# A change to a kernel

A Trainium2 kernel in raw Bass. Each change is traced through the code before it is run; then its result is given, and at the end why.

## The inputs

From the reference program:

~~~python
kernel_name = 'mk_adj_preln_d1_adj_r2_b2a7dd'
_drawn_inputs = setup_inputs
def setup_inputs(seed: int=0):
    np.random.seed(seed)
    _w = jnp.asarray
    def _rec_inputs():
        import jax
        import jax.numpy as jnp
        _gk = jax.random.key(seed)
        x = 7.22e-05 + 1 * jax.random.normal(jax.random.fold_in(_gk, 1), (4096, 512), jnp.float32)
        _a = jax.random.bernoulli(jax.random.fold_in(_gk, 2), 0.00195312, (4096, 4096))
        _a = jnp.logical_or(_a, jnp.swapaxes(_a, -1, -2))
        _a = jnp.logical_or(_a, jnp.eye(4096, dtype=bool))
        _af = _a.astype(jnp.float32)
        adj = _af
        return (x, adj)
    x, adj = _rec_inputs()
    def _L0_gnn_setup():
        import jax, jax.numpy as jnp
        import numpy as np
        N = 4096
        D = 512
        key = jax.random.key(seed)
        ks = jax.random.split(key, 13)
        w_scale = 1.0 / np.sqrt(D)
        inp = {'query': jax.random.normal(ks[0], (N, D), dtype=jnp.float32), 'key': jax.random.normal(ks[1], (N, D), dtype=jnp.float32), 'value': jax.random.normal(ks[2], (N, D), dtype=jnp.float32), 'adj_matrix': jax.random.randint(ks[3], (N, N), 0, 2).astype(jnp.float32), 'Wq': jax.random.normal(ks[4], (D, D), dtype=jnp.float32) * w_scale, 'bq': jax.random.normal(ks[5], (D,), dtype=jnp.float32) * 0.01, 'Wk': jax.random.normal(ks[6], (D, D), dtype=jnp.float32) * w_scale, 'bk': jax.random.normal(ks[7], (D,), dtype=jnp.float32) * 0.01, 'Wv': jax.random.normal(ks[8], (D, D), dtype=jnp.float32) * w_scale, 'bv': jax.random.normal(ks[9], (D,), dtype=jnp.float32) * 0.01, 'Wm': jax.random.normal(ks[10], (D, D), dtype=jnp.float32) * w_scale, 'bm': jax.random.normal(ks[11], (D,), dtype=jnp.float32) * 0.01}
        return inp
    _L0_gnn_all = _L0_gnn_setup()
    _L0_gnn_in = {k: v for k, v in _L0_gnn_all.items() if k in ('key', 'value', 'Wq', 'bq', 'Wk', 'bk', 'Wv', 'bv', 'Wm', 'bm')}
    del _L0_gnn_all
    return {'x': x, 'adj': adj, 'L0_gnn_key': _L0_gnn_in['key'], 'L0_gnn_value': _L0_gnn_in['value'], 'L0_gnn_Wq': _L0_gnn_in['Wq'], 'L0_gnn_bq': _L0_gnn_in['bq'], 'L0_gnn_Wk': _L0_gnn_in['Wk'], 'L0_gnn_bk': _L0_gnn_in['bk'], 'L0_gnn_Wv': _L0_gnn_in['Wv'], 'L0_gnn_bv': _L0_gnn_in['bv'], 'L0_gnn_Wm': _L0_gnn_in['Wm'], 'L0_gnn_bm': _L0_gnn_in['bm']}
def setup_inputs(seed=0):
    import zlib
    import numpy as np
    out = dict(_drawn_inputs(seed))
    spreads = {}
    factors = {'L0_gnn_bq': 64.0, 'L0_gnn_bk': 64.0, 'L0_gnn_bv': 6.089, 'L0_gnn_bm': 5.69}
    for name, (base, spread) in spreads.items():
        noise = np.random.default_rng([zlib.crc32(name.encode()), seed]).standard_normal(out[name].shape)
        drawn = base * np.exp(spread * noise) if base else spread * noise
        out[name] = jnp.asarray(drawn.astype(out[name].dtype))
    for name, factor in factors.items():
        out[name] = (out[name] * factor).astype(out[name].dtype)
    return out
~~~

## The kernel

This version passes the check below. Parts that the changes do not touch are left out, as marked.

~~~python
import concourse.bass as bass
from concourse import mybir
from contextlib import ExitStack
def adjacency_attention(nc, x, adj, key, value, Wq, bq, Wk, bk, Wv, bv, Wm, bm, out):
    fp32 = mybir.dt.float32
    fp16 = mybir.dt.float16
    bf16 = mybir.dt.bfloat16
    i32 = mybir.dt.int32
    ALU = mybir.AluOpType
    ACT = mybir.ActivationFunctionType
    X = mybir.AxisListType.X
    P = 128
    N, D = x.shape
    M = key.shape[0]
    ND = D // P
    CW = 512
    GW = 2 * CW
    G = M // GW
    PAIRS = 4
    BLK = 2 * PAIRS
# ... lines 21 to 26 left out
    OPS = 7
    HALF = D // 2
    EPS = 1e-5
    ROOT = float(N) ** 0.5
    TOP = 8192.0
    TOPQ = 4096.0
    PSCALE = 16384.0
# ... lines 34 to 36 left out
    ORDER = [1, 2, 5, 6, 3, 7, 4]
    Q_OP = {1: 0, 2: 1, 3: 6, 4: 2, 5: 3, 6: 4, 7: 5}
    K_OP = {1: 0, 2: 1, 3: 2, 4: 6, 5: 3, 6: 4, 7: 5}
# ... lines 40 to 42 left out
    with ctx:
        def sb(name, shape, dt=fp32):
            return ctx.enter_context(nc.sbuf_tensor(name, shape, dt))
        def sem(name):
            return ctx.enter_context(nc.semaphore(name))
        Kb = sb("Kb", [P, OPS, 4, 2, 2, P], fp16)
# ... lines 49 to 53 left out
        A_sb = sb("A_sb", [P, 2, ND, D], fp16)
        B_sb = sb("B_sb", [P, 2, ND, D], fp16)
        adjb = sb("adjb", [P, 2, GW])
        pT = sb("pT", [P, 4, 2, 4, P], fp16)
# ... lines 58 to 60 left out
        obias = sb("obias", [P, D])
        wrow = sb("wrow", [P, D])
        xq = sb("xq", [P, 2, D])
        xr = sb("xr", [P, D])
        row = sb("row", [P, 2, D], fp16)
# ... lines 66 to 73 stand in the diff
        wmax = sb("wmax", [P, 4])
        gmax = sb("gmax", [1, 8])
        ast, bst = sb("ast", [P, 8]), sb("bst", [P, 8])
        kst, vst = sb("kst", [P, 8]), sb("vst", [P, 8])
        kq = sb("kq", [P, 2])
# ... lines 79 to 85 left out
        cvec = sb("cvec", [P, BLK, 3])
        qst = sb("qst", [P, BLK, 5])
# ... lines 88 to 94 stand in the diff
        kd = nc.dram_tensor("k_pieces", (G, OPS, P, 4 * CW), fp16, kind="Internal").ap()
        vd = nc.dram_tensor("v_chunks", (G * VC, P, 2 * D), fp16, kind="Internal").ap()
# ... lines 97 to 99 left out
        O = [bank("O0"), bank("O1")]
        Mb = [bank("M0"), bank("M1")]
# ... lines 102 to 108 stand in the diff
        vflat = Vb[:, :, :, :].rearrange("p v h d -> p (v h d)").bitcast(fp32)
        Wm_sb = vflat[:, 0:2048].rearrange("p (k d) -> p k d", k=ND)
        Wv_sb = vflat[:, 2048:4096].rearrange("p (k d) -> p k d", k=ND)
        WmT = pT[:, :, :, :, :].rearrange("p s h m n -> p (s h m n)").bitcast(fp32).rearrange("p (k d) -> p k d", k=ND)
# ... lines 113 to 119 stand in the diff
        zt = [Zb[:, t, :, :].rearrange("p i n -> p (i n)") for t in range(2)]
# ... lines 121 to 132 stand in the diff
        JOBS = [("Q", 0), ("Q", 1)]
        EARLY, END = {}, {}
        def add_job(where, it, job):
# ... lines 136 to 188 left out
        for it in range(LAST):
# ... lines 190 to 194 left out
        A_PREP = {k: a for a, (w, k) in enumerate(AUX) if w == "prep"}
# ... lines 196 to 198 left out
        m_in, wv_in, bm_in, b_in = sem("m_in"), sem("wv_in"), sem("bm_in"), sem("b_in")
        kt_in = [sem(f"kt_in{g}") for g in range(8)]
        vt_in = [sem(f"vt_in{g}") for g in range(8)]
# ... lines 202 to 215 left out
        kt_mm, kt_hi, kt_lo, comb0 = sem("kt_mm"), sem("kt_hi"), sem("kt_lo"), sem("comb0")
        ident_ready, reps_ready = sem("ident_ready"), sem("reps_ready")
        start_mm, start_hi, start_act, start_dve = sem("start_mm"), sem("start_hi"), sem("start_act"), sem("start_dve")
        w_rows = sem("w_rows")
        ksq_a, ksq_d, vsq_a, vsq_d = sem("ksq_a"), sem("ksq_d"), sem("vsq_a"), sem("vsq_d")
        part_max, gm_flat, gm_max, gm_root, gm_all = (sem("part_max"), sem("gm_flat"), sem("gm_max"),
                                                      sem("gm_root"), sem("gm_all"))
        a_small, b_small, k_small, v_small = sem("a_small"), sem("b_small"), sem("k_small"), sem("v_small")
# ... lines 224 to 236 left out
        def wait(eng, s, v):
            if v > 0:
                eng.wait_ge(s, v)
# ... lines 240 to 253 left out
        def _(sp):
# ... lines 255 to 281 left out
            def job_send(n, h):
                job = JOBS[n]
                lo, hi = (0, 3) if h == 0 else (3, 7)
# ... lines 285 to 292 stand in the diff
                o = K_OP[p]
# ... lines 294 to 296 left out
                sp.dma_start(Kb[:, o, :, :, :, :].rearrange("p s h c n -> p (s h c n)"), kd[1, o, :, :]).then_inc(k_in[o], 16)
# ... lines 298 to 317 left out
            def store(k):
                wait(sp, res, k + 1)
                wait(sp, stored[k % 2], 16 * (k // 2))
# ... lines 321 to 333 stand in the diff
            wqv, wkv = [w.rearrange("(p k) d -> p k d", k=ND) for w in (Wq, Wk)]
# ... lines 335 to 345 left out
            job_send(0, 0)
# ... lines 347 to 360 stand in the diff
                if it >= 2:
# ... lines 362 to 367 left out
                    job_send(EARLY[it - 1], 1)
# ... lines 369 to 376 stand in the diff
                    x2_load(out_block(it - 3, 1))
# ... lines 378 to 413 left out
# ... lines 414 to 430 stand in the diff
        def _(pool):
            pool.memset(mhalf[:, :], -0.5)
# ... lines 433 to 439 stand in the diff
            pool.wait_ge(ident_ready, 1)
            pool.affine_select(out=ident[:, :], in_=ident[:, :], compare_op=ALU.not_equal, fill=1.0,
# ... lines 442 to 560 left out
        def _(pe):
# ... lines 562 to 565 left out
            def project(a, weights):
                wait(pe, ho_in, 16 * (a + 1))
                if a >= 2:
                    what, k = AUX[a - 2]
                    if what == "prep":
                        pe.wait_ge(m_free, k + 1)
                    else:
                        pe.wait_ge(res, k + 1)
                if a >= BLK and what == "prep":
                    pe.wait_ge(kx_lo, NR * sum(len(jobs) for it, jobs in KJ_AT.items() if it < k - BLK + 5))
                for f in range(ND):
                    last = split_product(Mb[a % 2][:, :], [ho[:, a % 2, h, f, :] for h in range(2)],
                                         [weights[:, h, f, :] for h in range(2)], f == 0, f == ND - 1)
                last.then_inc(proj, 1)
            def flat_max(c0, cols, n):
                pe.wait_ge(part_max, n)
                for c in range(cols):
                    last = nc.tensor.matmul(XB[0:1, c * P:(c + 1) * P], c0[:, c:c + 1], ident[:, :], start=True, stop=True)
# ... lines 584 to 590 stand in the diff
                    last = nc.tensor.matmul(A_BANKS[s][:, :], Wq_sb[:, k, s * P:(s + 1) * P], Wk_sb[:, k, :],
                                            start=(k == 0), stop=(k == ND - 1))
                    if k == ND - 1:
                        last.then_inc(start_mm, 1)
# ... lines 595 to 610 left out
# ... lines 611 to 625 stand in the diff
                left = HALF if o in (1, 2) else 0
                if o >= 3:
# ... lines 628 to 669 stand in the diff
# ... lines 670 to 690 left out
            def product(n, p):
                o, phase = K_OP[p], n // PAIRS
                if n % PAIRS == 0:
                    if phase == 0:
                        pe.wait_ge(kt_lo, 2 * (ORDER.index(p) + 1))
                    else:
                        pe.wait_ge(k_in[o], 16 * phase)
# ... lines 698 to 703 stand in the diff
                elif p == 2:
# ... lines 705 to 719 left out
                last.then_inc(prod, 1)
            def values(n, c):
                i, j = c // VC, c % VC
# ... lines 723 to 728 stand in the diff
# ... lines 729 to 733 left out
# ... lines 734 to 747 stand in the diff
                        product(n, p)
                    for _ in range(AFTER[at]):
                        if is_unit(v):
                            values(v, c)
# ... lines 752 to 760 stand in the diff
                    if at == 3 and it > 1:
                        for k in THROUGH_AT.get(it, []):
                            project(A_PREP[k], A_sb)
                    if at == 5 and out_block(it - 3, 1) is not None:
                        project(A_OUT[out_block(it - 3, 1)], B_sb)
# ... lines 766 to 780 stand in the diff
        def _(act):
# ... lines 782 to 788 left out
            for g in range(8):
# ... lines 790 to 795 stand in the diff
# ... lines 796 to 803 left out
            def square_k(g):
                act.wait_ge(kt_in[g], 16)
                wait(act, ksq_a, K_BY_ACT.index(g))
                nc.scalar.activation(a_scrap, K_TILE[g], ACT.Square, accum_out=ksum[:, g:g + 1]).then_inc(ksq_a, 1)
# ... lines 808 to 816 stand in the diff
                job = JOBS[n]
                x0, x1 = job_rows(n)
                act.wait_ge(q_scaled, 2 * job[1] + 2)
                wait(act, j_out[0], 16 * n)
                if n >= PAIRS:
                    act.wait_ge(kj_out, 16 * NK)
                nc.scalar.activation(qh[:, 0:2, 0, :], x0.rearrange("p (o d) -> p o d", o=2), ACT.Copy).then_inc(j_hi, 1)
                nc.scalar.activation(qh[:, 2, 0, :], x1[:, HALF:D], ACT.Copy).then_inc(j_hi, 1)
                wait(act, j_out[1], 16 * n)
                act.wait_ge(comb, 4 * n + 4)
                nc.scalar.activation(qh[:, 3:7, 0, :], cs[:, :, :], ACT.Copy).then_inc(j_hi, 1)
            def key_high(at):
# ... lines 829 to 835 stand in the diff
# ... lines 836 to 839 left out
                nc.scalar.activation(kstage[:, o0:o1, 0, :, :].rearrange("p o c n -> p o (c n)"),
                                     kx_bank(m, k)[:, 0:(o1 - o0) * HALF].rearrange("p (o d) -> p o d", o=o1 - o0),
                                     ACT.Copy, scale=kst[:, 4:5]).then_inc(kx_hi, 1)
# ... lines 843 to 849 stand in the diff
            square_k(1)
            act.wait_ge(start_mm, 1)
            nc.scalar.activation(wrow[:, :], O[1][:, :], ACT.Copy, scale=1.0 / (ROOT * HS))
            nc.scalar.activation(cst[:, :], Mb[1][:, 0:1], ACT.Copy, scale=1.0 / ROOT).then_inc(w_rows, 1)
            square_k(2)
            act.wait_ge(a_small, 5)
            for s in range(ND):
# ... lines 857 to 862 stand in the diff
            square_k(3)
            square_k(4)
            relu(3)
# ... lines 866 to 876 stand in the diff
                    b = n // SPAN * BLK + 2 * (n % PAIRS) + i
                    act.dma_start(adjb[:, i, :], adj[b * P:(b + 1) * P, group(n) * GW:(group(n) + 1) * GW])\
                        .then_inc(adj_in[i], 16)
            kv = key.rearrange("(g t s p) d -> g s p t d", t=2, s=4, p=P)
            def kin_load(m):
                if m >= NK:
                    return
                g, t = KJOBS[m]
                if m > 2:
                    act.wait_ge(kx_mm, NR * (m - 1 if m > 3 else 0) + 2)
                    act.wait_ge(kc, 4 * (m if m > 3 else 1))
                elif m > 0:
                    act.wait_ge(v0_lo, 2)
                act.wait_ge(ksq_d, 2)
                act.dma_start(kin_of(m), kv[g, t, :, :, :]).then_inc(kin_in[m % 3], 16)
# ... lines 892 to 916 left out
            def snapshot(n, p, i, at):
# ... lines 918 to 922 left out
                nc.scalar.activation(Zb[:, n % 2, i, at * CW:(at + 1) * CW], BANK_OF[p][:, :], ACT.Copy).then_inc(snap, 1)
            def exponent(n, i):
                if not is_unit(n):
                    return
# ... lines 927 to 941 stand in the diff
                                     scale=PSCALE).then_inc(p_hi, 1)
# ... lines 943 to 965 left out
            for it in range(LAST):
# ... lines 967 to 977 left out
# ... lines 978 to 991 stand in the diff
# ... lines 992 to 1004 left out
                if it in V_CONV:
# ... lines 1006 to 1017 stand in the diff
                rounds_high(it, 4)
                if is_unit(n):
# ... lines 1020 to 1039 stand in the diff
                    relu(k)
# ... lines 1041 to 1049 left out
                if it == 3:
                    kin_load(4)
# ... lines 1052 to 1068 stand in the diff
                    kin_load(1)
                    kin_load(2)
        @block.vector
        def _(dve):
            def ln_stats(k):
                s = k % 2
                dve.wait_ge(x_in[s], 16 * (k // 2 + 1))
                nc.vector.bn_stats(bn[:, s, :], xq[:, s, :]).then_inc(bn_ready, 1)
                dve.wait_ge(bn_ready, k + 1)
                nc.vector.bn_aggr(mv[:, s, :], bn[:, s, :]).then_inc(stats_ready, 1)
# ... lines 1079 to 1083 left out
            def dot(k):
                dve.wait_ge(h_lo, k + 1)
                dve.wait_ge(w_rows, 1)
                wait(dve, u_chain, 2 * (k - BLK) + 2)
                nc.vector.tensor_tensor_reduce(out=xq[:, k % 2, :], in0=xq[:, k % 2, :], in1=wrow[:, :], scale=1.0,
                                               scalar=cst[:, 0:1], op0=ALU.mult, op1=ALU.add,
                                               accum_out=cvec[:, k % BLK, 2:3]).then_inc(dotted, 1)
# ... lines 1091 to 1110 left out
            def units(k):
                kk, u16 = k % BLK, k % (2 * BLK)
                dve.wait_ge(q_chain, 4 * k + 3)
                nc.vector.tensor_scalar(unit[:, u16:u16 + 1], qst[:, kk, 2:3], kq[:, 0:1], None, ALU.mult)
                nc.vector.tensor_scalar(per[:, u16:u16 + 1], qst[:, kk, 3:4], kq[:, 1:2], None, ALU.mult).then_inc(u_chain, 1)
                dve.wait_ge(dotted, k + 1)
                dve.wait_ge(u_chain, 2 * k + 1)
                nc.vector.tensor_scalar(rs[:, u16, :], cvec[:, kk, :], per[:, u16:u16 + 1], None, ALU.mult).then_inc(u_chain, 1)
            def scale_of(st, chain, src, least, top, unit_of):
                nc.vector.tensor_scalar_max(st[:, 0:1], src, least).then_inc(chain, 1)
                dve.wait_ge(chain, 1)
                nc.vector.tensor_scalar(st[:, 2:3].bitcast(i32), st[:, 0:1].bitcast(i32), EXPONENT, None,
                                        ALU.bitwise_and).then_inc(chain, 1)
                dve.wait_ge(chain, 2)
                nc.vector.reciprocal(st[:, 3:4], st[:, 2:3]).then_inc(chain, 1)
                nc.vector.tensor_scalar(st[:, 5:6], st[:, 2:3], unit_of, None, ALU.mult).then_inc(chain, 1)
                dve.wait_ge(chain, 4)
                nc.vector.tensor_scalar(st[:, 4:5], st[:, 3:4], top, None, ALU.mult).then_inc(chain, 1)
                nc.vector.tensor_scalar(st[:, 6:7], st[:, 3:4], 1.0 / unit_of, None, ALU.mult).then_inc(chain, 1)
            def largest(at, weights):
                for m, w in enumerate(weights):
                    last = nc.vector.tensor_reduce(wmax[:, at + m:at + m + 1], w.rearrange("p k d -> p (k d)"), X,
                                                   ALU.max, apply_absolute_value=True)
                last.then_inc(part_max, 1)
            def widest(c, n, cols):
                dve.wait_ge(gm_flat, n)
                return nc.vector.tensor_reduce(gmax[0:1, c:c + cols], XB[0:1, 0:cols * P].rearrange("p (c n) -> p c n", c=cols), X, ALU.max)
# ... lines 1138 to 1165 left out
            for s in range(ND):
                dve.wait_ge(start_hi, s + 1)
                nc.vector.scalar_tensor_tensor(out=A_sb[:, 1, s, :], in0=A_BANKS[s][:, :], scalar=ast[:, 4:5], in1=A_sb[:, 0, s, :],
                                               op0=ALU.mult, op1=ALU.subtract).then_inc(start_dve, 1)
            def square_k(g):
                dve.wait_ge(kt_in[g], 16)
                wait(dve, ksq_d, (g - 5) // 2)
                rows = K_TILE[g]
                nc.vector.tensor_tensor_reduce(out=d_scrap, in0=rows, in1=rows, scale=1.0, scalar=0.0, op0=ALU.mult,
# ... lines 1175 to 1181 stand in the diff
            def round_low(m, k):
                dve.wait_ge(kx_hi, NR * m + k + 1)
                o0, o1 = ROUNDS[k]
                nc.vector.scalar_tensor_tensor(out=kstage[:, o0:o1, 1, :, :].rearrange("p o c n -> p o (c n)"),
# ... lines 1186 to 1188 left out
                                               op0=ALU.mult, op1=ALU.subtract).then_inc(kx_lo, 1)
            def rounds_low(it, *ats):
                for at in ats:
                    for m, k in rounds_at(it, at):
# ... lines 1193 to 1199 stand in the diff
                    m = 2 * at + c
# ... lines 1201 to 1236 stand in the diff
                dve.wait_ge(gmw, 2)
# ... lines 1238 to 1247 stand in the diff
                nc.vector.tensor_reduce(vst[:, 0:1], vsum[:, :], X, ALU.max).then_inc(part_max, 1)
                widest(6, 4, 1).then_inc(gm_max, 1)
                dve.wait_ge(gm_all, 4)
# ... lines 1251 to 1279 left out
            def largest_of(n, i):
# ... lines 1281 to 1285 left out
                nc.vector.tensor_tensor_reduce(out=z, in0=drop[:, :], in1=z, scale=1.0,
# ... lines 1287 to 1293 stand in the diff
                    return
                kk, g = blk8(n, i), group(n)
# ... lines 1296 to 1335 left out
            for it in range(LAST):
# ... lines 1337 to 1350 left out
                small(u, 1)
# ... lines 1352 to 1359 stand in the diff
                    units(3)
# ... lines 1361 to 1388 left out
                if is_unit(n):
# ... lines 1390 to 1399 stand in the diff
# ... lines 1400 to 1404 left out
                if it == 0:
                    evict_q(4)
# ... lines 1407 to 1420 stand in the diff
                if it == 1:
                    evict_q(6)
# ... lines 1423 to 1431 stand in the diff
                        nc.vector.scalar_tensor_tensor(out=Vb[:, 4 * t:4 * t + 4, 1, :], in0=V_TILE[6 + t].rearrange("p (j d) -> p j d", j=4),
                                                       scalar=vst[:, 4:5], in1=Vb[:, 4 * t:4 * t + 4, 0, :],
                                                       op0=ALU.mult, op1=ALU.subtract).then_inc(v0_lo, 1)
# ... lines 1435 to 1448 left out
    for i, (shape, dtype) in enumerate(_OUTS):
# ... lines 1450 to 1454 left out
~~~

## The check

Each version is built for the chip and then run in the instruction-level simulator with its race detector on. The run must end, and the outputs must be finite and agree with the reference within bounds. A version can fail by a data race, a semaphore race, a deadlock, NaN or inf, wrong values, a read of memory that it has not written, or a refusal by the build. The simulator fills memory that was never written with NaN and refuses most reads of bytes that still belong to an earlier tile.

## Change 1, to the kernel above

~~~diff
--- before.py
+++ after.py
@@ -66,8 +66,8 @@
         ho = sb("ho", [P, 2, 2, ND, P], fp16)
         cs = sb("cs", [P, 4, HALF])
         qh = sb("qh", [P, OPS, 2, HALF], fp16)
-        kin = sb("kin", [P, 2, D])
-        vin = sb("vin", [P, 2, D])
+        kv4 = sb("kv4", [P, 4, D])
+        ones = sb("ones", [1, P])
         ident = sb("ident", [P, P])
         bqc, bkc, bvc = sb("bqc", [P, ND]), sb("bkc", [P, ND]), sb("bvc", [P, ND])
         ksum, vsum = sb("ksum", [P, 8]), sb("vsum", [P, 8])
@@ -88,7 +88,7 @@
         unit = sb("unit", [P, 2 * BLK])
         per = sb("per", [P, 2 * BLK])
         rs = sb("rs", [P, 2 * BLK, 3])
-        mrun, nb = sb("mrun", [P, BLK, G]), sb("nb", [P, BLK, G])
+        mrun, nb = sb("mrun", [P, BLK, G]), sb("nb", [P, 2])
         ps, corr = sb("ps", [P, BLK, G]), sb("corr", [P, BLK, G])
         lsum = sb("lsum", [P, BLK, G])
         rcp = sb("rcp", [P, 2, 2])
@@ -102,7 +102,7 @@
         XB = bank("XB")
         BANK_OF = {1: Sb, 6: Sb, 7: Sb, 2: Sc, 4: Sc, 5: Se, 3: Se}
         A_BANKS = [Sb, Sc, Se, O[0]]
-        ones = vin[0:1, 0, 0:P]
+        kin, vin = kv4[:, 0:2, :], kv4[:, 2:4, :]
         oflat = Oacc[:, :, :].rearrange("p b d -> p (b d)")
         Wq_sb = oflat[:, 0:2048].rearrange("p (k d) -> p k d", k=ND)
         Wk_sb = oflat[:, 2048:4096].rearrange("p (k d) -> p k d", k=ND)
@@ -113,7 +113,8 @@
         reps = ph[:, :, :, :, :].rearrange("p s t h d -> p (s t h d)").bitcast(fp32)
         def rep(i):
             return reps[:, i * ND * P:(i + 1) * ND * P].rearrange("p (k n) -> p k n", k=ND)
-        bqrep, bkrep, bvrep = rep(0), rep(1), rep(2)
+        bqrep, bkrep = rep(0), rep(1)
+        bvrep = xr[:, :].rearrange("p (k n) -> p k n", k=ND)
         kflat = Kb[:, :, :, :, :, :].rearrange("p o s h c n -> p (o s h c n)").bitcast(fp32)
         qflat = qrow[:, :, :].rearrange("p b d -> p (b d)")
         qTflat = qT[:, :, :, :, :, :].rearrange("p r o h c n -> p (r o h c n)").bitcast(fp32)
@@ -121,12 +122,11 @@
         K_TILE = [zt[0], zt[1], qflat[:, 0:2048], qflat[:, 2048:4096],
                   kflat[:, 0:2048], kflat[:, 2048:4096], kflat[:, 4096:6144], qTflat[:, 0:2048]]
         V_ORDER = [2, 3, 4, 5, 6, 7, 0, 1]
-        v_slots = [oflat[:, 0:2048], oflat[:, 2048:4096], pT[:, :, :, :, :].rearrange("p s h m n -> p (s h m n)").bitcast(fp32)]
-        V_TILE = [v_slots[s] for s in (0, 1, 2, 0, 1, 0, 1, 0)]
-        V_AFTER = [None, None, None, 0, 1, 3, 4, 5]
-        V_BY_ACT, V_BY_DVE = [2, 0, 4, 6, 7], [1, 3, 5]
+        V_TILE = [adjb[:, :, :].rearrange("p i n -> p (i n)"), reps, kv4[:, :, :].rearrange("p t d -> p (t d)"),
+                  qTflat[:, 3072:5120], qTflat[:, 5120:7168], kflat[:, 5120:7168], oflat[:, 0:2048], oflat[:, 2048:4096]]
+        V_BY_ACT, V_BY_DVE = [0, 5, 3, 6, 7], [1, 2, 4]
         K0C = oflat.rearrange("p (t s d) -> p t s d", t=4, s=4)
-        KT_BANKS = [O[0], O[1], XB]
+        KT_BANKS = [O[1], XB]
         a_scrap = drop[:, :].bitcast(bf16)
         d_scrap = kin[:, :, :].rearrange("p t d -> p (t d)").bitcast(bf16)
         vout = xr[:, :].bitcast(fp16).rearrange("p (h d) -> p h d", h=2)
@@ -285,8 +285,11 @@
                 wait(sp, j_lo_p, 3 * n + 2 + h)
                 n0 = (job[1] // PAIRS - 1) * SPAN + 12 + job[1] % PAIRS
                 wait(sp, prod, OPS * (n0 + 1))
-                if job[1] < 2:
+                if n < 2:
                     sp.wait_ge(ksq_d, 2)
+                if 0 < n < PAIRS:
+                    sp.wait_ge(vsq_a, 3)
+                    sp.wait_ge(vsq_d, 3)
                 sp.dma_start_transpose(qT[:, job[1] % PAIRS, lo:hi, :, :, :].rearrange("p o h c n -> p (o h c) n"),
                                        qh[:, lo:hi, :, :].rearrange("p o h d -> p (o h d)")).then_inc(j_out[h], 16)
             def k_load(n, p):
@@ -321,13 +324,7 @@
                 sp.dma_start(out[k * P:(k + 1) * P, :], Oacc[:, k % BLK, :]).then_inc(stored[k % 2], 16)
             vt = value.rearrange("(g j p) d -> g p j d", p=P, j=4)
             def v_tile(n):
-                m = V_AFTER[n]
-                if m in V_BY_ACT:
-                    sp.wait_ge(vsq_a, V_BY_ACT.index(m) + 1)
-                elif m in V_BY_DVE:
-                    sp.wait_ge(vsq_d, V_BY_DVE.index(m) + 1)
-                elif n < 2:
-                    sp.wait_ge(kt_mm, 2 * OPS)
+                sp.wait_ge(kt_mm, 2 * OPS)
                 sp.dma_start(V_TILE[n].rearrange("p (j d) -> p j d", j=4), vt[V_ORDER[n], :, :, :]).then_inc(vt_in[n], 16)
             x_load(0)
             x_load(1)
@@ -347,14 +344,12 @@
             job_send(0, 1)
             prep_T(4)
             prep_T(5)
-            v_tile(2)
-            v_tile(0)
-            v_tile(1)
             job_send(1, 0)
             job_send(1, 1)
             x_load(6)
             x_load(7)
-            v_tile(3)
+            v_tile(6)
+            v_tile(7)
             for it in range(LAST):
                 n, u, v = it, it - 1, it - 2
                 p_T(it - 2, 1, 1)
@@ -369,8 +364,6 @@
                 if it - 1 in END:
                     job_send(END[it - 1], 0)
                     job_send(END[it - 1], 1)
-                if it == 1:
-                    v_tile(6)
                 if out_block(it - 4, 1) is not None:
                     store(out_block(it - 4, 1))
                 if out_block(it - 3, 1) is not None:
@@ -414,17 +407,13 @@
                 if v % PAIRS == PAIRS - 1 and v >= 0:
                     for j in range(4, VC - 1):
                         v_load(VC * (v // PAIRS + 1) + j)
-                if it == 1:
-                    v_tile(7)
                 if n == PAIRS - 1:
                     k_load(n, 4)
                 if v % PAIRS == PAIRS - 1 and v >= 0:
                     v_load(VC * (v // PAIRS + 1) + VC - 1)
                 if it == 0:
-                    v_tile(4)
                     for k in IN_AT[0]:
                         prep_T(k)
-                    v_tile(5)
             for s in range(2):
                 sp.wait_ge(stored[s], 16 * (NB // 2))
         @block.gpsimd
@@ -433,7 +422,7 @@
             pool.memset(half[:, :], 0.5)
             pool.memset(hscale[:, :], HS)
             pool.memset(eps[:, :], EPS)
-            pool.memset(ones, 1.0)
+            pool.memset(ones[:, :], 1.0)
             pool.memset(cvec[:, :, 0:1], 1e-5)
             pool.memset(cvec[:, :, 1:2], -1e9)
             pool.memset(ident[:, :], 0.0).then_inc(ident_ready, 1)
@@ -584,7 +573,7 @@
                 last.then_inc(gm_flat, 1)
             def spread_max(c, s, n):
                 pe.wait_ge(s, n)
-                nc.tensor.matmul(XB[:, 300:301], ones, gmax[0:1, c:c + 1], start=True, stop=True).then_inc(gm_all, 1)
+                nc.tensor.matmul(XB[:, 300:301], ones[0:1, :], gmax[0:1, c:c + 1], start=True, stop=True).then_inc(gm_all, 1)
             def a_chunk(k):
                 pe.wait_ge(w_in[k], 32)
                 for s in range(ND):
@@ -611,15 +600,6 @@
             for k in range(ND):
                 last = nc.tensor.matmul(XB[:, :], bqrep[:, k, :], Wk_sb[:, k, :], start=(k == 0), stop=(k == ND - 1))
             last.then_inc(start_mm, 1)
-            pe.wait_ge(start_dve, ND)
-            project(0, A_sb)
-            pe.wait_ge(w_rows, 1)
-            project(1, A_sb)
-            project(2, A_sb)
-            pe.wait_ge(w_rows, 2)
-            flat_max(kst[:, 0:1], 1, 2)
-            spread_max(5, gm_root, 1)
-            project(3, A_sb)
             def key_transposes(at):
                 o = K_OP[ORDER[at]]
                 rows = zt[1 if o == 2 else 0].rearrange("p (s d) -> p s d", s=4)
@@ -628,42 +608,35 @@
                     pe.wait_ge(comb0, {3: 1, 4: 2, 5: 3, 6: 4}[o])
                 for c in range(2):
                     m = 2 * at + c
-                    wait(pe, kt_lo, m - 2)
+                    wait(pe, kt_lo, m - 1)
                     if m == 0:
-                        pe.wait_ge(start_dve, ND)
+                        pe.wait_ge(w_rows, 1)
                     if m == 1:
-                        pe.wait_ge(w_rows, 1)
-                    if m == 2:
                         pe.wait_ge(k_small, 1)
+                        pe.wait_ge(b_small, 1)
                     for s in range(4):
                         src = rows[:, s, left + c * P:left + (c + 1) * P] if o < 3 else K0C[:, o - 3, s, c * P:(c + 1) * P]
-                        last = nc.tensor.transpose(KT_BANKS[m % 3][:, s * P:(s + 1) * P], src, ident[:, :])
+                        last = nc.tensor.transpose(KT_BANKS[m % 2][:, s * P:(s + 1) * P], src, ident[:, :])
                     last.then_inc(kt_mm, 1)
             wmv = Wm_sb.rearrange("f s (e k) -> f s k e", k=ND)
             def weight_transposes():
                 pe.wait_ge(m_in, 16)
-                pe.wait_ge(kt_lo, 2 * OPS)
                 for k in range(ND):
-                    if k >= 2:
-                        pe.wait_ge(start_act, k - 1)
                     for s in range(ND):
-                        last = nc.tensor.transpose(O[k % 2][:, s * P:(s + 1) * P], wmv[:, s, k, :], ident[:, :])
+                        last = nc.tensor.transpose(A_BANKS[k][:, s * P:(s + 1) * P], wmv[:, s, k, :], ident[:, :])
                     last.then_inc(start_mm, 1)
             def b_product(s):
                 if s == 0:
                     pe.wait_ge(wv_in, 16)
-                if s < 2:
-                    pe.wait_ge(start_act, ND)
-                else:
-                    pe.wait_ge(start_dve, ND + s - 1)
+                pe.wait_ge(start_act, ND)
                 for k in range(ND):
-                    last = nc.tensor.matmul(O[s % 2][:, :], Wv_sb[:, k, s * P:(s + 1) * P], WmT[:, k, :],
+                    last = nc.tensor.matmul(A_BANKS[s][:, :], Wv_sb[:, k, s * P:(s + 1) * P], WmT[:, k, :],
                                             start=(k == 0), stop=(k == ND - 1))
                 last.then_inc(start_mm, 1)
             def out_bias():
-                pe.wait_ge(b_small, 1)
+                pe.wait_ge(start_dve, 2 * ND)
                 for k in range(ND):
-                    last = nc.tensor.matmul(XB[:, :], bvrep[:, k, :], WmT[:, k, :], start=(k == 0), stop=(k == ND - 1))
+                    last = nc.tensor.matmul(O[0][:, :], bvrep[:, k, :], WmT[:, k, :], start=(k == 0), stop=(k == ND - 1))
                 last.then_inc(start_mm, 1)
             def key_round(m, k):
                 rows = kin_of(m)
@@ -698,6 +671,8 @@
                 if group(n) == 0:
                     j = JOB_AT[("Q", n // SPAN * PAIRS + n % PAIRS)]
                     pe.wait_ge(j_out[0 if Q_OP[p] < 3 else 1], 16 * (j + 1))
+                if n == 0 and p == 1:
+                    pe.wait_ge(start_dve, 2 * ND)
                 if p == 1:
                     wait(pe, cadd, 4 * (n - 1) + 3)
                     wait(pe, snap, 4 * (n - 1) + 4)
@@ -723,6 +698,8 @@
                 phase = n // PAIRS
                 if j % 4 == 0:
                     pe.wait_ge(pT_in[2 * i + j // 4], 16 * (n + 1))
+                if n == 0 and c == 0:
+                    pe.wait_ge(start_dve, 2 * ND + 1)
                 if j == 0:
                     wait(pe, oacc, 2 * (n - 1) + i + 1)
                 if i == 0 and n % PAIRS == 0:
@@ -734,14 +711,29 @@
                 last = split_product(O[i][:, :], [pT[:, 2 * i + j // 4, h, j % 4, :] for h in range(2)],
                                      [Vb[:, (phase * VC + j) % VS, h, :] for h in range(2)], j == 0, j == VC - 1)
                 last.then_inc(pv, 1)
+            pe.wait_ge(start_dve, ND)
+            project(0, A_sb)
+            pe.wait_ge(w_rows, 1)
+            project(1, A_sb)
+            project(2, A_sb)
+            weight_transposes()
+            pe.wait_ge(w_rows, 2)
+            flat_max(kst[:, 0:1], 1, 2)
+            spread_max(5, gm_root, 1)
+            project(3, A_sb)
+            b_product(0)
+            b_product(1)
+            flat_max(wmax[:, 2:4], 2, 3)
+            spread_max(3, gm_max, 3)
+            b_product(2)
+            b_product(3)
+            key_transposes(0)
+            key_transposes(1)
             for it in range(LAST):
                 n, v = it, it - 2
                 c = 0
                 for at, p in enumerate(ORDER):
                     if it == 0:
-                        if at == 0:
-                            key_transposes(0)
-                            key_transposes(1)
                         if at + 2 < OPS:
                             key_transposes(at + 2)
                     if is_unit(n):
@@ -752,9 +744,7 @@
                         c += 1
                     for m, k in rounds_at(it, at):
                         key_round(m, k)
-                    if at == 1 and it == 1:
-                        b_product(2)
-                        b_product(3)
+                    if at == 3 and it == 0:
                         out_bias()
                     if at == 2 and out_block(it - 3, 0) is not None:
                         project(A_OUT[out_block(it - 3, 0)], B_sb)
@@ -766,15 +756,9 @@
                 if it == 0:
                     project(A_PREP[4], A_sb)
                     project(A_PREP[5], A_sb)
-                    weight_transposes()
-                    flat_max(wmax[:, 2:4], 2, 3)
-                    spread_max(3, gm_max, 3)
-                    b_product(0)
-                    b_product(1)
                 if it == 1:
                     project(A_PREP[6], A_sb)
                     project(A_PREP[7], A_sb)
-                    pe.wait_ge(start_dve, ND + ND + 1)
                     flat_max(vst[:, 0:1], 1, 4)
                     spread_max(7, gm_root, 2)
         @block.scalar
@@ -790,6 +774,13 @@
                 act.dma_start(K_TILE[g].rearrange("p (j d) -> p j d", j=4), kt[g, :, :, :]).then_inc(kt_in[g], 16)
             act.dma_start(Wm_sb, Wm.rearrange("(k p) d -> p k d", p=P)).then_inc(m_in, 16)
             act.dma_start(Wv_sb, Wv.rearrange("(p k) d -> p k d", k=ND)).then_inc(wv_in, 16)
+            vt = value.rearrange("(g j p) d -> g p j d", p=P, j=4)
+            def v_tile(n):
+                act.dma_start(V_TILE[n].rearrange("p (j d) -> p j d", j=4), vt[V_ORDER[n], :, :, :]).then_inc(vt_in[n], 16)
+            v_tile(0)
+            v_tile(2)
+            v_tile(3)
+            v_tile(4)
             def relu(k):
                 wait(act, xn_ready, k + 1)
                 wait(act, ho_in, 16 * A_PREP[k])
@@ -808,9 +799,9 @@
             def square_v(n):
                 act.wait_ge(vt_in[n], 16)
                 act.wait_ge(ksq_a, len(K_BY_ACT))
-                wait(act, vsq_a, V_BY_ACT.index(n) if n == 7 else 0)
                 if n >= 6:
                     act.wait_ge(p_lo, 2)
+                    wait(act, vsq_a, V_BY_ACT.index(n))
                 scrap = V_TILE[n] if n < 6 else zt[0]
                 nc.scalar.activation(scrap, V_TILE[n], ACT.Square, accum_out=vsum[:, n:n + 1]).then_inc(vsq_a, 1)
             def job_high(n):
@@ -829,7 +820,9 @@
                 for c in range(2):
                     m = 2 * at + c
                     act.wait_ge(kt_mm, m + 1)
-                    nc.scalar.activation(Kb[:, K_OP[ORDER[at]], :, 0, c, :], KT_BANKS[m % 3][:, :].rearrange("p (s n) -> p s n", s=4),
+                    if K_OP[ORDER[at]] >= 5:
+                        act.wait_ge(vsq_a, V_BY_ACT.index(5) + 1)
+                    nc.scalar.activation(Kb[:, K_OP[ORDER[at]], :, 0, c, :], KT_BANKS[m % 2][:, :].rearrange("p (s n) -> p s n", s=4),
                                          ACT.Copy, scale=kst[:, 4:5]).then_inc(kt_hi, 1)
             def round_high(m, k):
                 act.wait_ge(kx_mm, NR * m + k + 1)
@@ -843,7 +836,7 @@
             def b_high(s):
                 act.wait_ge(start_mm, 11 + s)
                 act.wait_ge(b_small, 5)
-                nc.scalar.activation(B_sb[:, 0, s, :], O[s % 2][:, :], ACT.Copy, scale=bst[:, 4:5]).then_inc(start_hi, 1)
+                nc.scalar.activation(B_sb[:, 0, s, :], A_BANKS[s][:, :], ACT.Copy, scale=bst[:, 4:5]).then_inc(start_hi, 1)
             relu(0)
             square_k(0)
             relu(1)
@@ -857,6 +850,7 @@
                 act.wait_ge(start_mm, 2 + s)
                 nc.scalar.activation(A_sb[:, 0, s, :], A_BANKS[s][:, :], ACT.Copy, scale=ast[:, 4:5]).then_inc(start_hi, 1)
             act.wait_ge(start_mm, 6)
+            v_tile(1)
             act.wait_ge(a_small, 6)
             nc.scalar.activation(qbias[:, :], XB[:, :], ACT.Copy, scale=ast[:, 6:7]).then_inc(w_rows, 1)
             relu(2)
@@ -866,11 +860,18 @@
             q_scale(0)
             q_scale(1)
             square_k(6)
+            act.wait_ge(ksq_a, len(K_BY_ACT))
+            v_tile(5)
+            job_high(0)
+            for k in range(ND):
+                act.wait_ge(start_mm, 7 + k)
+                nc.scalar.activation(WmT[:, k, :], A_BANKS[k][:, :], ACT.Copy).then_inc(start_act, 1)
             act.wait_ge(k_small, 5)
+            square_v(0)
+            for k in range(ND):
+                b_high(k)
             key_high(0)
             key_high(1)
-            job_high(0)
-            key_high(2)
             def adj_load(n, i):
                 if is_unit(n):
                     wait(act, masked, 2 * (n - 1) + i + 1)
@@ -927,15 +928,17 @@
                 kk, g, u16 = blk8(n, i), group(n), blk16(n, i)
                 act.wait_ge(nbd, 2 * n + i + 1)
                 if g > 0:
-                    nc.scalar.activation(corr[:, kk, g:g + 1], mrun[:, kk, g - 1:g], ACT.Exp, bias=nb[:, kk, g:g + 1],
+                    nc.scalar.activation(corr[:, kk, g:g + 1], mrun[:, kk, g - 1:g], ACT.Exp, bias=nb[:, i:i + 1],
                                          scale=unit[:, u16:u16 + 1])
                 z = Zb[:, n % 2, i, :]
-                nc.scalar.activation(z, z, ACT.Exp, bias=nb[:, kk, g:g + 1], scale=unit[:, u16:u16 + 1],
+                nc.scalar.activation(z, z, ACT.Exp, bias=nb[:, i:i + 1], scale=unit[:, u16:u16 + 1],
                                      accum_out=ps[:, kk, g:g + 1]).then_inc(expd, 1)
             def p_high(n, i):
                 if not is_unit(n):
                     return
                 act.wait_ge(expd, 2 * n + i + 1)
+                if n == 0:
+                    act.wait_ge(vsq_d, 1)
                 for t in range(2):
                     wait(act, pT_in[2 * i + t], 16 * n)
                 nc.scalar.activation(ph[:, i, :, 0, :], Zb[:, n % 2, i, :].rearrange("p (t d) -> p t d", t=2), ACT.Copy,
@@ -978,14 +981,16 @@
                 rounds_high(it, 0)
                 absolute(u, 1)
                 if it == 0:
+                    act.wait_ge(vsq_a, 1)
                     adj_load(0, 0)
                     adj_load(0, 1)
-                    kin_load(0)
                 else:
                     adj_load(n, 1)
                 if it == 0:
+                    key_high(2)
                     key_high(3)
                     key_high(4)
+                    square_v(5)
                 if it in V_CONV:
                     value_high(V_CONV[it][0])
                 rounds_high(it, 1)
@@ -1006,12 +1011,16 @@
                     v_store(V_CONV[it][0])
                 if it == 0:
                     key_high(6)
+                    square_v(3)
                     relu(4)
                     q_scale(2)
                     q_scale(3)
                     relu(5)
                     job_high(1)
                 p_high(u, 1)
+                if it == 1:
+                    square_v(6)
+                    square_v(7)
                 rounds_high(it, 3)
                 if it in EARLY:
                     job_high(EARLY[it])
@@ -1020,20 +1029,11 @@
                     snapshot(n, 7, 1, 0)
                     k_load(n, 3)
                     k_load(n, 7)
-                if it == 0:
-                    square_v(2)
-                    square_v(0)
                 absolute(n, 0)
                 adj_load(n + 1, 0)
                 if it > 1 and it + 1 in V_CONV:
                     vin_load(V_CONV[it + 1][0])
                 rounds_high(it, 5)
-                if it == 0:
-                    for k in range(ND):
-                        act.wait_ge(start_mm, 7 + k)
-                        act.wait_ge(vsq_a, 1)
-                        nc.scalar.activation(WmT[:, k, :], O[k % 2][:, :], ACT.Copy).then_inc(start_act, 1)
-                    square_v(4)
                 for k in THROUGH_AT.get(it, []):
                     q_scale(k)
                 for k in IN_AT.get(it, []):
@@ -1052,17 +1052,12 @@
                 if it in KJ_AT:
                     k_send(KJ_AT[it][-1])
                 if it == 0:
-                    b_high(0)
-                    b_high(1)
-                if it == 1:
-                    square_v(6)
-                    square_v(7)
-                    b_high(2)
-                    b_high(3)
-                    act.wait_ge(v_small, 5)
+                    act.wait_ge(vsq_d, 2)
+                    kin_load(0)
                     vin_load(V_CONV[2][0])
                     vin_load(V_CONV[2][1])
-                    act.wait_ge(start_mm, 15)
+                if it == 1:
+                    act.wait_ge(v_small, 5)
                     for t in range(2):
                         nc.scalar.activation(Vb[:, 4 * t:4 * t + 4, 0, :], V_TILE[6 + t].rearrange("p (j d) -> p j d", j=4),
                                              ACT.Copy, scale=vst[:, 4:5]).then_inc(v0_hi, 1)
@@ -1175,7 +1170,6 @@
                                                op1=ALU.add, accum_out=ksum[:, g:g + 1]).then_inc(ksq_d, 1)
             def square_v(n):
                 dve.wait_ge(vt_in[n], 16)
-                dve.wait_ge(ksq_d, 2)
                 rows = V_TILE[n]
                 nc.vector.tensor_tensor_reduce(out=rows, in0=rows, in1=rows, scale=1.0, scalar=0.0, op0=ALU.mult,
                                                op1=ALU.add, accum_out=vsum[:, n:n + 1]).then_inc(vsq_d, 1)
@@ -1193,7 +1187,7 @@
                         round_low(m, k)
             def b_low(s):
                 dve.wait_ge(start_hi, ND + s + 1)
-                nc.vector.scalar_tensor_tensor(out=B_sb[:, 1, s, :], in0=O[s % 2][:, :], scalar=bst[:, 4:5], in1=B_sb[:, 0, s, :],
+                nc.vector.scalar_tensor_tensor(out=B_sb[:, 1, s, :], in0=A_BANKS[s][:, :], scalar=bst[:, 4:5], in1=B_sb[:, 0, s, :],
                                                op0=ALU.mult, op1=ALU.subtract).then_inc(start_dve, 1)
             def key_low(at):
                 for c in range(2):
@@ -1201,36 +1195,9 @@
                     o = K_OP[ORDER[at]]
                     dve.wait_ge(kt_hi, m + 1)
                     nc.vector.scalar_tensor_tensor(out=Kb[:, o, :, 1, c, :],
-                                                   in0=KT_BANKS[m % 3][:, :].rearrange("p (s n) -> p s n", s=4),
+                                                   in0=KT_BANKS[m % 2][:, :].rearrange("p (s n) -> p s n", s=4),
                                                    scalar=kst[:, 4:5], in1=Kb[:, o, :, 0, c, :],
                                                    op0=ALU.mult, op1=ALU.subtract).then_inc(kt_lo, 1)
-            square_k(5)
-            evict_q(0)
-            dot(2)
-            evict_q(1)
-            dot(3)
-            square_k(7)
-            dve.wait_ge(ksq_a, 6)
-            dve.wait_ge(ksq_d, 2)
-            nc.vector.tensor_reduce(kst[:, 0:1], ksum[:, :], X, ALU.max).then_inc(part_max, 1)
-            widest(4, 2, 1).then_inc(gm_max, 1)
-            dve.wait_ge(gm_all, 2)
-            scale_of(kst, k_small, XB[:, 300:301], 2.0 ** -40, TOPQ, 1.0 / (TOPQ * TOPQ * ROOT))
-            dve.wait_ge(k_small, 6)
-            nc.vector.tensor_tensor(kq[:, 0:1], kst[:, 5:6], ast[:, 5:6], ALU.mult)
-            nc.vector.tensor_tensor(kq[:, 1:2], kst[:, 6:7], ast[:, 6:7], ALU.mult).then_inc(k_small, 1)
-            key_low(0)
-            key_low(1)
-            dve.wait_ge(k_small, 7)
-            units(0)
-            units(1)
-            key_low(2)
-            ln_stats(4)
-            ln_stats(5)
-            def largest_b():
-                dve.wait_ge(m_in, 16)
-                dve.wait_ge(wv_in, 16)
-                largest(2, (Wm_sb, Wv_sb))
             def scale_b():
                 dve.wait_ge(gm_max, 2)
                 widest(0, 3, 2).then_inc(gmw, 1)
@@ -1238,10 +1205,40 @@
                 nc.vector.tensor_tensor(gmax[0:1, 3:4], gmax[0:1, 0:1], gmax[0:1, 1:2], ALU.mult).then_inc(gm_max, 1)
                 dve.wait_ge(gm_all, 3)
                 scale_of(bst, b_small, XB[:, 300:301], 2.0 ** -40, 2 * TOP / D, D / (2 * TOP))
+            square_k(5)
+            evict_q(0)
+            dot(2)
+            evict_q(1)
+            dot(3)
+            square_k(7)
+            dve.wait_ge(m_in, 16)
+            nc.vector.tensor_reduce(wmax[:, 2:3], Wm_sb.rearrange("p k d -> p (k d)"), X, ALU.max, apply_absolute_value=True)
+            dve.wait_ge(ksq_a, 6)
+            dve.wait_ge(ksq_d, 2)
+            nc.vector.tensor_reduce(kst[:, 0:1], ksum[:, :], X, ALU.max).then_inc(part_max, 1)
+            widest(4, 2, 1).then_inc(gm_max, 1)
+            dve.wait_ge(gm_all, 2)
+            scale_of(kst, k_small, XB[:, 300:301], 2.0 ** -40, TOPQ, 1.0 / (TOPQ * TOPQ * ROOT))
+            dve.wait_ge(wv_in, 16)
+            nc.vector.tensor_reduce(wmax[:, 3:4], Wv_sb.rearrange("p k d -> p (k d)"), X, ALU.max,
+                                    apply_absolute_value=True).then_inc(part_max, 1)
+            dve.wait_ge(k_small, 6)
+            nc.vector.tensor_tensor(kq[:, 0:1], kst[:, 5:6], ast[:, 5:6], ALU.mult)
+            nc.vector.tensor_tensor(kq[:, 1:2], kst[:, 6:7], ast[:, 6:7], ALU.mult).then_inc(k_small, 1)
+            dve.wait_ge(k_small, 7)
+            units(0)
+            units(1)
+            scale_b()
+            for k in range(ND):
+                b_low(k)
+            key_low(0)
+            key_low(1)
+            ln_stats(4)
+            ln_stats(5)
             def bias_out():
                 dve.wait_ge(start_mm, 15)
                 dve.wait_ge(bm_in, 16)
-                nc.vector.tensor_tensor(obias[:, :], XB[:, :], obias[:, :], ALU.add).then_inc(start_dve, 1)
+                nc.vector.tensor_tensor(obias[:, :], O[0][:, :], obias[:, :], ALU.add).then_inc(start_dve, 1)
             def value_scale():
                 dve.wait_ge(vsq_a, len(V_BY_ACT))
                 dve.wait_ge(vsq_d, len(V_BY_DVE))
@@ -1287,7 +1284,7 @@
                                                scalar=mrun[:, kk, g - 1:g] if g > 0 else -3.4e38,
                                                op0=ALU.add, op1=ALU.max, accum_out=mrun[:, kk, g:g + 1]).then_inc(maxd, 1)
                 dve.wait_ge(maxd, 2 * n + i + 1)
-                nc.vector.tensor_scalar(nb[:, kk, g:g + 1], mrun[:, kk, g:g + 1], unit[:, u16:u16 + 1], -1.0, ALU.mult, ALU.mult)\
+                nc.vector.tensor_scalar(nb[:, i:i + 1], mrun[:, kk, g:g + 1], unit[:, u16:u16 + 1], -1.0, ALU.mult, ALU.mult)\
                     .then_inc(nbd, 1)
             def row_sum(n, i):
                 if not is_unit(n):
@@ -1352,8 +1349,11 @@
                 largest_of(u, 1)
                 row_sum(u, 0)
                 if it == 0:
+                    key_low(2)
+                    square_v(1)
                     key_low(3)
                     key_low(4)
+                    square_v(2)
                     evict_q(2)
                     units(2)
                     evict_q(3)
@@ -1390,10 +1390,8 @@
                     add_up(n, 7, 1, 1, 4 * n + 4)
                 rounds_low(it, 5)
                 if it == 0:
-                    square_v(1)
-                    largest_b()
-                if it == 1:
-                    square_v(5)
+                    square_v(4)
+                    bias_out()
                 small(n, 0)
                 if is_unit(n):
                     add_up(n, 4, 1, 0, 4 * n + 4)
@@ -1407,14 +1405,10 @@
                     units(4)
                     evict_q(5)
                     units(5)
-                    scale_b()
                     ln_stats(6)
                     ln_stats(7)
                     normalise(6)
                     normalise(7)
-                    square_v(3)
-                    b_low(0)
-                    b_low(1)
                     dot(6)
                     dot(7)
                 rounds_low(it, 6)
@@ -1423,9 +1417,6 @@
                     units(6)
                     evict_q(7)
                     units(7)
-                    b_low(2)
-                    b_low(3)
-                    bias_out()
                     value_scale()
                     for t in range(2):
                         dve.wait_ge(v0_hi, t + 1)
~~~

### Trace

1. Hunks in order.
   - Buffers: `kin` and `vin` become halves of `kv4` [P,4,D], and `ones` becomes its own [1,P] buffer. `nb` shrinks to [P,2]. `bvrep` moves from `reps` to `xr`.
   - Tables: `V_TILE` becomes eight places: `adjb`, `reps` (that is `ph`), all of `kv4`, two ranges of `qTflat`, one of `kflat`, two of `oflat`. `V_AFTER` goes, and `KT_BANKS` is two banks.
   - SP: `job_send` gains waits on `vsq_a` and `vsq_d`. Its `v_tile` only serves tiles 6 and 7.
   - Pool: the `ones` memset covers the new buffer.
   - PE: start-up work is reordered. Weight transposes and B products move to `A_BANKS`, `out_bias` moves to O[0], and new waits stand in `product` and `values`.
   - ACT: issues `v_tile(0)`, `(2)`, `(3)`, `(4)` at the start, and (1) and (5) later. `square_v`, `WmT`, `b_high` and `key_high` move.
   - DVE: `square_v` loses `dve.wait_ge(ksq_d, 2)`. `b_low`, `scale_b` and `bias_out` move earlier.

2. `ones`. `pool.memset(ones[:, :], 1.0)` precedes the memset that increments `ident_ready`, on the same engine. `spread_max` reads `ones[0:1, :]`, a [1,128] operand. It follows a chain through `flat_max`, which uses `ident`. The name and shape are right, and no other printed line uses the bytes.

3. `nb` with two columns. `largest_of(n, i)` writes `nb[:, i:i+1]`, and `exponent(n, i)` reads it after `nbd` reaches 2n+i+1. Could DVE write n=1, i=0 while ACT still reads n=0, i=0? In iteration 1 DVE runs `row_sum(u, 0)` with u=0 before the later `largest_of(n, 0)`, and a row sum needs `ps` from that exponent. The wait inside `row_sum` is left out, so the printed code does not settle this.

4. Tile 0 in `adjb` (2 × 1024 = 2048 floats). `square_v(0)` is the first ACT square, so `vsq_a` becomes 1. `act.wait_ge(vsq_a, 1)` stands before `adj_load(0, 0)`. The reuse is ordered.

5. Tile 1 in `reps`. `v_tile(1)` follows `act.wait_ge(start_mm, 6)`. That count covers the `bqrep` matmul into XB, which PE issues after the earlier start products, and matmuls complete in program order. `bvrep` no longer lies there. `p_high(0, ·)` waits for `vsq_d` at 1, and DVE's first value square is tile 1, after `key_low(2)`. That closes the reuse of `ph`.

6. Tile 2 in `kv4`. The load is `v_tile(2)` in ACT's opening lines, right after the loads of the keys, `Wm` and `Wv`. ACT's new `v_tile` holds only `act.dma_start(V_TILE[n]...).then_inc(vt_in[n], 16)`, with no wait. It writes `kv4[:, 0:4, :]`, which is 8192 bytes per partition. Who else touches those bytes during start-up?
   - The later `kin_load(0)` and both `vin_load` calls follow `act.wait_ge(vsq_d, 2)`, and DVE's second square is tile 2. Those uses are covered.
   - The unchanged line `d_scrap = kin[:, :, :].rearrange("p t d -> p (t d)").bitcast(bf16)` is the other. With `kin = kv4[:, 0:2, :]`, `d_scrap` is 1024 floats, or 2048 bf16 elements: bytes 0 to 4095 of `kv4`, the first half of tile 2.

7. Who writes `d_scrap`? DVE's `square_k(g)`, with g = 5 and then 7: `dve.wait_ge(kt_in[g], 16)`, `wait(dve, ksq_d, (g - 5) // 2)`, then `tensor_tensor_reduce(out=d_scrap, ...)`.
   - For g=5 the waits are `kt_in[5]` at 16 and none on `ksq_d`. For g=7 they are `kt_in[7]` at 16 and `ksq_d` at 1.
   - Neither mentions `vt_in[2]`, so the DMA need not have landed before the square. The DMA does not wait for `ksq_d`, so the square need not have finished before the DMA.
   - Does queue order help? `kt_in[7]`'s load is issued before `v_tile(2)` on ACT. The Trainium skill's page on DMA says two DMAs through the same engine are not ordered in completion and that only the completion semaphore orders them. In any case the key load's arrival lets the square start about when the value tile is landing.

8. Could another printed wait on DVE order them? The sequence is `square_k(5)`, `evict_q(0)`, `dot(2)`, `evict_q(1)`, `dot(3)`, `square_k(7)`.
   - `dot` waits for `h_lo`, `w_rows` and perhaps `u_chain`. None follows from completion of `v_tile(2)`; its own semaphore `vt_in[2]` is first waited for in `square_v(2)`, in iteration 0.
   - Waits hidden before the opening loads could only delay ACT's issue. For them to order the square first, ACT would have to know `square_k(7)` complete before the load, as by a wait for `ksq_d` at 2. But `square_k(7)` needs `kt_in[7]`, issued in the loop just before, and nothing waits between that loop and `v_tile(2)`.
   - So the second scratch write and the DMA write are unordered in the printed lines, and no hidden wait on ACT can put that square first. It is a write against a write on the same SBUF bytes. If the square lands later, it also spoils the value rows that `square_v(2)` sums into `vsum`.

9. Remaining places. Tiles 3 and 4 occupy `qTflat` 3072 to 7167. A job slot is 1792 floats, so they overlap slots 1 to 3 and not slot 0. `job_send` for n = 1..3 waits for `vsq_a` ≥ 3 (ACT order 0, 5, 3) and `vsq_d` ≥ 3 (DVE order 1, 2, 4), which covers both. `K_TILE[7]` ends at 2047, below 3072.

10. Tile 5 at `kflat` 5120 overlaps `K_TILE[6]` (4096 to 6143). `act.wait_ge(ksq_a, len(K_BY_ACT))` precedes `v_tile(5)`. It overlies operators 5 and 6, and `key_high` waits for `vsq_a` ≥ 2 when the operator is 5 or more. `square_v(5)` precedes `key_high(5)` in ACT's order, so there is no self-wait.

11. PSUM banks. `KT_BANKS[m % 2]` is reused after `kt_lo` ≥ m-1, which counts the eviction of m-2. `A_BANKS` serve the weight transposes, then B products after `start_act` ≥ 4. The first product waits for `start_dve` at 8, after all `b_low`. `out_bias` writes O[0] after the same count, and `values` waits for 9. These orders close.

12. Start-up cycles. SP blocks in `job_send(1, 0)` until iteration 0's squares. Those need only job 0 and `prep_T(4)`, `(5)`, both issued earlier by SP. No cycle shows in the printed lines.

13. Weighing. The pair in steps 6 to 8 is certain on every schedule, since no semaphore joins the two, and it occurs in the first microseconds. The open point on `nb` is only possible, and later. The race detector should report the overlap of `d_scrap` with value tile 2 before any wrong value is compared. Forecast: data race.

Verdict before the run: it fails with a data race (chance of passing: 5 in 100).

### Result

The version failed with a data race.

~~~text
RaceCondition: Single-core race (core 0)
WRITE(kv4) without proper synchronization with prior op WRITE(kv4) that updates vt_in2 to 16, but this WRITE only waited on vt_in2 >= 0. The prior op is SDMA packets on HWDGE queue of Activation (qActDynamicHW) engines 0,1,2,3,4,5,6,7,8,9,10,11,12,13,14,15 (#15 on engine 0).
Prior Instruction I-11187 : ACT DMACopy out=[dt.float32@kv4_set:[[2048, 128], [512, 4], [1, 512]]] in=[dt.float32@in_L0_gnn_value_dram_set+1048576:[[512, 128], [65536, 4], [1, 512]]] queue=qActDynamicHW mode=Copy oob_is_err=True cce_op=AluOpType.bypass single_packet=False ant_dge_precooked=True  update:S[vt_in2]+=16
Current Instruction I-14806 : DVE TENSOR_TENSOR_REDUCE wait:S[kt_in5]>=16 out=[dt.bfloat16@kv4_set:[[4096, 128], [1, 2048]], dt.float32@ksum_set+5:[[8, 128], [1, 1]]] in=[dt.float32@Kb_set+2048:[[7168, 128], [1, 2048]], dt.float32@Kb_set+2048:[[7168, 128], [1, 2048]], 0, 1] isa_opcode=174 verify=True op_name=TENSOR_TENSOR_REDUCE rd1_en=True subdim=0 shape=CustomDveShape.TTSS imm2=0.0 row=1 perf_max=0 stateful=False 
~~~

## Trying a fix

Steps 6 to 8 found it. Prior I-11187 is `v_tile(2)` into `kv4`, updating `vt_in2`; current I-14806 is `square_k(5)`, waiting only on `kt_in5` and writing 2048 bf16 through `d_scrap`. The repair must hold that load until `ksq_d` is 2.

~~~diff
--- before.py
+++ after.py
@@ -779,5 +779,4 @@
                 act.dma_start(V_TILE[n].rearrange("p (j d) -> p j d", j=4), vt[V_ORDER[n], :, :, :]).then_inc(vt_in[n], 16)
             v_tile(0)
-            v_tile(2)
             v_tile(3)
             v_tile(4)
@@ -863,4 +862,6 @@
             act.wait_ge(ksq_a, len(K_BY_ACT))
             v_tile(5)
+            act.wait_ge(ksq_d, 2)
+            v_tile(2)
             job_high(0)
             for k in range(ND):
~~~

At `ksq_d` 2 both scratch writes have finished, and `square_v(2)` still waits for `vt_in[2]`. The new ACT wait needs DVE through `square_k(7)`; ACT has already issued its key load, `relu(3)` and `q_scale(1)`, so no printed cycle appears. Later users of `kv4` wait for `vsq_d` 2. What weighs against a pass is a second fault in this large reordering, likely at left-out uses of `xr`, `nb` or the moved banks. Chance of passing: 62 in 100.

The patched version deadlocked.

~~~text
DeadlockException: Deadlock detected!
simulate(): machine quiescent with 27 timeline(s) still parked — deadlock:
  core 0 I-11298: parked on SemWait { wait: SyncWait { sync_type: semaphore, id: 175, ant_name: Some("kt_mm"), wait_mode: sem_ge_imm, wait_value: Some(7), wait_reg: None }, receive_overhead_ns: 8 }
  core 0 I-11300: parked on DeviceAcquire { device: Engine { engine: Activation, component: WAIT_STAGE }, role: OTHER, parts: DeviceParts { mask: 65535, mode: 0 } }
  core 0 I-11302: parked on DeviceAcquire { device: Engine { engine: Activation, component: WAIT_STAGE }, role: OTHER, parts: DeviceParts { mask: 65535, mode: 0 } }
  core 0 I-11304: parked on DeviceAcquire { device: Engine { engine: Activation, component: WAIT_STAGE }, role: OTHER, parts: DeviceParts { mask: 65535, mode: 0 } }
[cut]
~~~

### A second try, on top of the first

The first fault is gone: ACT passed the moved `v_tile(2)`, and the deadlock that the race hid now shows. I-11298 needs `kt_mm` 7, so it is `key_high(3)`, m=6; the cut list names no other engine. PE must finish `product(0, 1)`, then `key_transposes(3)`, which needs `kt_lo` 5 and `comb0` 2. The change put the supplier of `kt_lo` 5 at risk. `key_low(2)`, which gives `kt_lo` 5, now stands inside iteration 0, behind left-out DVE lines. `kin_load(0)` went to the end of ACT's iteration 0, behind this very wait. A repair restores both places, which requires squaring tile 2 first in `kv4`; `p_high` then needs `vsq_d` 2 for tile 1.

~~~diff
--- before.py
+++ after.py
@@ -125,5 +125,5 @@
         V_TILE = [adjb[:, :, :].rearrange("p i n -> p (i n)"), reps, kv4[:, :, :].rearrange("p t d -> p (t d)"),
                   qTflat[:, 3072:5120], qTflat[:, 5120:7168], kflat[:, 5120:7168], oflat[:, 0:2048], oflat[:, 2048:4096]]
-        V_BY_ACT, V_BY_DVE = [0, 5, 3, 6, 7], [1, 2, 4]
+        V_BY_ACT, V_BY_DVE = [0, 5, 3, 6, 7], [2, 1, 4]
         K0C = oflat.rearrange("p (t s d) -> p t s d", t=4, s=4)
         KT_BANKS = [O[1], XB]
@@ -874,4 +874,5 @@
             key_high(0)
             key_high(1)
+            key_high(2)
             def adj_load(n, i):
                 if is_unit(n):
@@ -940,5 +941,5 @@
                 act.wait_ge(expd, 2 * n + i + 1)
                 if n == 0:
-                    act.wait_ge(vsq_d, 1)
+                    act.wait_ge(vsq_d, 2)
                 for t in range(2):
                     wait(act, pT_in[2 * i + t], 16 * n)
@@ -986,8 +987,9 @@
                     adj_load(0, 0)
                     adj_load(0, 1)
+                    act.wait_ge(vsq_d, 1)
+                    kin_load(0)
                 else:
                     adj_load(n, 1)
                 if it == 0:
-                    key_high(2)
                     key_high(3)
                     key_high(4)
@@ -1054,6 +1056,4 @@
                     k_send(KJ_AT[it][-1])
                 if it == 0:
-                    act.wait_ge(vsq_d, 2)
-                    kin_load(0)
                     vin_load(V_CONV[2][0])
                     vin_load(V_CONV[2][1])
@@ -1233,6 +1233,8 @@
             for k in range(ND):
                 b_low(k)
+            square_v(2)
             key_low(0)
             key_low(1)
+            key_low(2)
             ln_stats(4)
             ln_stats(5)
@@ -1351,9 +1353,7 @@
                 row_sum(u, 0)
                 if it == 0:
-                    key_low(2)
                     square_v(1)
                     key_low(3)
                     key_low(4)
-                    square_v(2)
                     evict_q(2)
                     units(2)
~~~

`kt_lo` reaches 6 before DVE's loop, and `kin_in[0]` no longer depends on `kt_mm` 7, as in the passing version. ACT waits for `vsq_d` 1 after issuing tile 2, so that square can run; `p_high` at 2 still covers tile 1 and `job_send` at 3 still covers all. The blocked PE wait is inferred rather than shown, and later hazards in moved buffers or banks remain possible, which leaves the outcome near even. Chance of passing: 55 in 100.

The patched version passed the check.

The pass confirms the moves together (the patched version was not run on a chip). The `ksq_d` wait orders the scratch writes before the tile's DMA, which cures the race. It gives up the opening-line load of tile 2, and `kin_load(0)` its late place. "The repair must hold that load" is too strong: a scratch outside `kv4` would also do. "A repair restores both places" is unproven: the blocked wait was guessed from left-out lines.

## Why change 1 failed

The deciding rule, from the Trainium skill's DMA page, is that data is known to have landed only at the full completion semaphore. Before the change `kin` was a buffer of its own, no value tile lay there, and `kin_load` held `act.wait_ge(ksq_d, 2)` before its DMA. A chip is exposed to the race too: a square landing after the DMA replaces half of the tile before `square_v(2)` sums it. The wrong value itself was not run.

The second fault falls under another rule: a wait must not need work that stands behind the waiter's own progress. With three `KT_BANKS`, transpose m=6 waited for `kt_lo` 4, and DVE supplied 6 before its loop. With two banks it waits for 5, while only 4 come before the loop; the fifth needs `key_low(2)`, behind left-out DVE lines of iteration 0. That those lines close the cycle is likely, not shown.

The trace in hindsight. The forecast of a data race was right, and steps 6 to 8 decided it; the race message names the g=5 square, one of the two that step 7 followed.

Step 11 checked that the banks are reused in order, but did not compare the count that m=6 needs with what DVE supplies before its loop. Step 12 found no cycle in the printed lines, and the first patched run deadlocked, so that freedom did not extend to the left-out lines. Its sentence that iteration 0's squares "need only job 0" and `prep_T` was too narrow: `square_v(5)` and `square_v(3)` stand behind `key_high(3)` on ACT, and so also need `kt_lo` 5 and `comb0` 2. Step 10's place for `key_high(5)` rests partly on such lines too. Step 13's "first microseconds" is a guess, since nothing printed times it.

Step 3 left `nb[:, i:i+1]` open. The patched version keeps it and passes the simulator, which settles that doubt for the check but not for a chip. The placements of steps 4, 5, 9, 10 and 11 also remain; only the count in `p_high` became 2, because tile 2 is now squared before tile 1.

To carry over. When a buffer is merged or lent to an early DMA, list every alias of its bytes, scratch outputs included, and check that each access through another alias is ordered after that DMA's completion or before the DMA's issue. When a bank is taken away or a supplier moved, recount what each wait needs against what is supplied before it.
